# A change to a kernel

A Trainium2 kernel in raw Bass. Each change is traced through the code before it is run; then its result is given, and at the end why.

## The inputs

From the reference program:

~~~python
kernel_name = 'mk_dlrm_tower_d1_rec_r8_c60c62'
~~~

The reference program's inputs, by name, type and shape:

~~~text
r_dense_features: float32 [512, 128]
ids: int32 [512, 26]
tbl_0: float32 [1250, 128]
tbl_1: float32 [1250, 128]
tbl_2: float32 [1000, 128]
tbl_3: float32 [1000, 128]
tbl_4: float32 [1250, 128]
tbl_5: float32 [12500, 128]
tbl_6: float32 [1250, 128]
tbl_7: float32 [1000, 128]
tbl_8: float32 [1250, 128]
tbl_9: float32 [12500, 128]
tbl_10: float32 [1250, 128]
tbl_11: float32 [1000, 128]
tbl_12: float32 [1250, 128]
tbl_13: float32 [12500, 128]
tbl_14: float32 [1000, 128]
tbl_15: float32 [12500, 128]
tbl_16: float32 [12500, 128]
tbl_17: float32 [125000, 128]
tbl_18: float32 [12500, 128]
tbl_19: float32 [1250, 128]
tbl_20: float32 [12500, 128]
tbl_21: float32 [1250, 128]
tbl_22: float32 [1250, 128]
tbl_23: float32 [1250, 128]
tbl_24: float32 [1000, 128]
tbl_25: float32 [1000, 128]
W_top1: float32 [607, 512]
b_top1: float32 [512]
W_top2: float32 [512, 256]
b_top2: float32 [256]
W_top3: float32 [256, 1]
~~~

## The kernel

This version passes the check below.

~~~python
def dlrm_tower(nc, r_dense_features, ids, ids_cols, tables, W_top1, b_top1, W_top2, b_top2, W_top3, out):
    import concourse.bass as bass
    from concourse import mybir
    from contextlib import ExitStack
    fp32 = mybir.dt.float32
    i32 = mybir.dt.int32
    fp16 = mybir.dt.float16
    bf16 = mybir.dt.bfloat16
    fp32r = mybir.dt.float32r
    ALU = mybir.AluOpType
    ACT = mybir.ActivationFunctionType
    P = 128
    B, F = ids.shape
    D = tables[0].shape[1]
    H1, H2 = W_top2.shape
    NT = B // P
    QUAD = 32
    SPG = P // QUAD
    NV = F + 1
    DENSE = F
    GPT = P // SPG
    GPB = 8
    NG = GPT // GPB
    NC = F // SPG
    NK = NC * SPG
    NX = F - NK
    assert NX == 2
    N1 = H1 // P
    N2 = H2 // P
    REPEATS = {DENSE: NV, F - 1: NV + 1}
    PAD = NV + NX
    M = QUAD * (SPG - 1) + PAD
    ONE = QUAD * (SPG - 1) + NV
    HOT = [25, 24, 14, 11, 7, 3]
    HC = 8
    HP = tables[HOT[0]].shape[0] // HC
    assert all(tables[f].shape[0] == HP * HC <= 2048 for f in HOT) and HP <= P
    HS = HP // 16 * 16
    HA = 1
    HV = HC - HA
    LATE_FROM = 1
    LATE = [2]
    HOT = HOT + LATE
    LOADS = 3
    WARM = 10
    NH = len(HOT)
    NF = NH - len(LATE)
    COLD = [f for f in range(F) if f not in HOT or f in LATE]
    SLOTS = [[21, 22, 23, DENSE], [17, 18, 19, 20], [12, 13, 15, 16], [8, 9, 10], [4, 5, 6], [1, 2], [0]]
    NQ = len(SLOTS)
    AFTER = [[], [0], [1], [2, 3], [4, 5], [6]]
    assert len(AFTER) == NF and sum(AFTER, []) == list(range(NQ))
    assert sorted(sum(SLOTS, [f for f in HOT if f not in LATE])) == list(range(NV))
    def slots_of(t, q):
        return [slot for slot in SLOTS[q] if t < LATE_FROM or slot not in LATE]
    def looked_up(k):
        return slice(LATE_FROM * P if HOT[k] in LATE else 0, B)
    def runs(t, q):
        found = []
        for at, slot in enumerate(slots_of(t, q)):
            if found and found[-1][1] + found[-1][2] == slot:
                found[-1][2] += 1
            else:
                found.append([at, slot, 1])
        return found
    with ExitStack() as ctx:
        def sb(name, shape, dt=fp32):
            return ctx.enter_context(nc.sbuf_tensor(name, shape, dt))
        def ps(name, shape):
            return ctx.enter_context(nc.psum_tensor(name, shape, fp32))
        def sem(name):
            return ctx.enter_context(nc.semaphore(name))
        ids_sb = sb("ids_sb", [P, NT, F], i32)
        dense = sb("dense", [P, NT, D])
        emb = sb("emb", [P, 2, len(COLD), D])
        vecT = sb("vecT", [P, B, QUAD])
        pairs = sb("pairs", [P, NC, B])
        w1_pair = sb("w1_pair", [P, NC, H1])
        w1_dense = sb("w1_dense", [P, 2, H1])
        w1_sum = sb("w1_sum", [P, H1])
        w2 = sb("w2", [P, N1, H2])
        w3 = sb("w3", [P, N2])
        b2 = sb("b2", [P, N2])
        h1T = sb("h1T", [P, N1, B])
        h2T = sb("h2T", [P, N2, B])
        y = sb("y", [1, P, NT])
        ones_row = sb("ones_row", [1, B])
        ident = sb("ident", [P, P])
        row_int = sb("row_int", [HP, 1], i32)
        row_of = sb("row_of", [HP, 1])
        hot_ids = sb("hot_ids", [P, LOADS, B], i32)
        hot_rel = sb("hot_rel", [HP, 2, B], fp16)
        hot_far = sb("hot_far", [HP, B], bf16)
        one_hot = sb("one_hot", [HP, 2, HC, B], fp32r)
        hot_tab = sb("hot_tab", [HP, LOADS, HC, D])
        hot_part = sb("hot_part", [HP, 2, 2, HC, D], fp32r)
        filling = sb("filling", [P, 2 + HA])
        tp = [ps(f"tp{i}", [P, 4, P]) for i in range(2)]
        gram = [ps(f"gram{i}", [P, GPB, P]) for i in range(2)]
        mlp = [ps(f"mlp{i}", [P, 4, P]) for i in range(2)]
        ids_in = sem("ids_in")
        dense_in = sem("dense_in")
        gathered = [[sem(f"gathered{t}_{q}") for q in range(NQ)] for t in range(NT)]
        hot_ids_in = [sem(f"hot_ids_in{k}") for k in range(NH)]
        hot_tab_in = [sem(f"hot_tab_in{k}") for k in range(NH)]
        rows_int = sem("rows_int")
        rows_set = sem("rows_set")
        rel_set = sem("rel_set")
        one_hot_dve = sem("one_hot_dve")
        far_set = sem("far_set")
        one_hot_act = sem("one_hot_act")
        high_set = sem("high_set")
        first_high_set = sem("first_high_set")
        filling_set = sem("filling_set")
        low_set = sem("low_set")
        hot_done = sem("hot_done")
        hot_set = sem("hot_set")
        w1_in = sem("w1_in")
        wd_in = sem("wd_in")
        w23_in = sem("w23_in")
        w1_zero = sem("w1_zero")
        gaps_in = sem("gaps_in")
        ones_set = sem("ones_set")
        pads_set = sem("pads_set")
        ident_zero = sem("ident_zero")
        ident_set = sem("ident_set")
        wsum_set = sem("wsum_set")
        transposed = sem("transposed")
        vec_set = sem("vec_set")
        gram_done = sem("gram_done")
        extra_act = sem("extra_act")
        extra_dve = sem("extra_dve")
        pairs_act = sem("pairs_act")
        pairs_dve = sem("pairs_dve")
        mlp1_done = sem("mlp1_done")
        h1_act = sem("h1_act")
        h1_dve = sem("h1_dve")
        mlp2_done = sem("mlp2_done")
        h2_set = sem("h2_set")
        mlp3_done = sem("mlp3_done")
        y_set = sem("y_set")
        y_out = sem("y_out")
        block = ctx.enter_context(nc.Block())
        @block.sync
        def _(sp):
            sp.dma_start(ids_sb[:], ids.rearrange("(p t) f -> p t f", t=NT)).then_inc(ids_in, 16)
            def load_hot(k):
                table = tables[HOT[k]].rearrange("(p c) d -> p c d", c=HC)
                if k >= LOADS:
                    sp.wait_ge(rel_set, k - LOADS + 1)
                col = ids_cols[HOT[k]:HOT[k] + 1, :]
                sp.dma_start(hot_ids[:, k % LOADS, :], col.to_broadcast([P, B])).then_inc(hot_ids_in[k], 16)
                if k >= LOADS:
                    sp.wait_ge(low_set, k - LOADS + 1)
                sp.dma_start(hot_tab[0:HS, k % LOADS], table[0:HS]).then_inc(hot_tab_in[k], 16)
                sp.dma_start(hot_tab[HS:HP, k % LOADS], table[HS:HP]).then_inc(hot_tab_in[k], 16)
            for k in range(LOADS):
                load_hot(k)
            sp.dma_start(dense[:], r_dense_features.rearrange("(p t) d -> p t d", t=NT)).then_inc(dense_in, 16)
            sp.dma_start(w1_dense[:, 0], W_top1[0:D, :]).then_inc(wd_in, 16)
            sp.dma_start(w1_dense[:, 1], W_top1[W_top1.shape[0] - D:, :]).then_inc(wd_in, 16)
            sp.wait_ge(w1_zero, 1)
            row = D + F
            for i in range(NK):
                if i % 5 == 0 and LOADS + i // 5 < NH:
                    load_hot(LOADS + i // 5)
                j, c = i % SPG, i // SPG
                n = F - 1 - i
                sp.dma_start(w1_pair[QUAD * j + i + 1:QUAD * j + F, c, :], W_top1[row:row + n, :]).then_inc(w1_in, 16)
                row += n
            for j in range(SPG):
                sp.dma_start(w1_pair[QUAD * j + DENSE:QUAD * j + DENSE + 1, :, :],
                             W_top1[D + j:D + NK:SPG, :].rearrange("(o c) n -> o c n", o=1)).then_inc(w1_in, 16)
            sp.dma_start(w1_pair[NV:NV + 1, 0:NX, :],
                         W_top1[D + NK:D + F, :].rearrange("(o c) n -> o c n", o=1)).then_inc(w1_in, 16)
            sp.dma_start(w1_pair[NV + 1:NV + 2, 0, :], W_top1[row:row + 1, :]).then_inc(w1_in, 16)
            sp.dma_start(w1_pair[ONE:ONE + 1, NC - 1, :], b_top1.rearrange("(o n) -> o n", o=1)).then_inc(w1_in, 16)
            for j in range(1, SPG):
                gap = slice(QUAD * j + NV, QUAD * (j + 1))
                chunks = NC - 1 if j == SPG - 1 else NC
                sp.dma_start(pairs[gap, 0:chunks, :], w1_pair[gap, 0:chunks, :]).then_inc(gaps_in, 16)
            sp.dma_start(pairs[NV:QUAD, NX:NC, :], w1_pair[NV:QUAD, NX:NC, :]).then_inc(gaps_in, 16)
            sp.dma_start(pairs[PAD:QUAD, 0:NX, :], w1_pair[PAD:QUAD, 0:NX, :]).then_inc(gaps_in, 16)
            sp.dma_start(pairs[ONE + 1:P, NC - 1, :], w1_pair[ONE + 1:P, NC - 1, :]).then_inc(gaps_in, 16)
            sp.wait_ge(ones_set, 1)
            sp.dma_start(pairs[ONE:ONE + 1, NC - 1, :], ones_row[:]).then_inc(gaps_in, 16)
            sp.dma_start(w2[:], W_top2.rearrange("(k p) n -> p k n", p=P)).then_inc(w23_in, 16)
            with nc.allow_non_contiguous_dma(reason="two short columns"):
                sp.dma_start(w3[:], W_top3.rearrange("(k p) o -> p (k o)", p=P)).then_inc(w23_in, 16)
                sp.dma_start(b2[:], b_top2.rearrange("(k p) -> p k", p=P)).then_inc(w23_in, 16)
            sp.wait_ge(y_set, NT)
            sp.dma_start(out.rearrange("(o b) n -> o (b n)", o=1), y[:].rearrange("o p t -> o (p t)")).then_inc(y_out, 16)
            sp.wait_ge(y_out, 16)
        W1_LOADS = NK + SPG + 3
        GAP_LOADS = SPG + 3
        @block.gpsimd
        def _(pool):
            nc.gpsimd.memset(ident[:], 0.0).then_inc(ident_zero, 1)
            pool.wait_ge(ident_zero, 1)
            nc.gpsimd.affine_select(out=ident[:], in_=ident[:], compare_op=ALU.not_equal, fill=1.0,
                                    base=0, pattern=[[-1, P]], channel_multiplier=1).then_inc(ident_set, 1)
            nc.gpsimd.iota(row_int[:], [[0, 1]], base=0, channel_multiplier=-HC).then_inc(rows_int, 1)
            nc.gpsimd.memset(ones_row[:], 1.0).then_inc(ones_set, 1)
            pool.wait_ge(ids_in, 16)
            for t in range(NT):
                for q in range(NQ):
                    if t >= 2:
                        pool.wait_ge(transposed, (t - 2) * NQ + q + 1)
                    for f in slots_of(t, q):
                        if f == DENSE:
                            continue
                        nc.gpsimd.indirect_dma_start(emb[:, t % 2, COLD.index(f), :], None, tables[f],
                                                     bass.IndirectOffsetOnAxis(ids_sb[:, t, f:f + 1], 0)
                                                     ).then_inc(gathered[t][q], 16)
        def hot_psum(k):
            n = (looked_up(k).stop - looked_up(k).start) // P
            if k >= NF:
                return gram[0][:, 0:n, :]
            return gram[k // 2 % 2][:, 4 * (k % 2):4 * (k % 2) + n, :]
        def h1_psum(half):
            return mlp[half][:, 0:2]
        def h2_psum(t, n):
            return tp[1][:, 0] if t == NT - 1 and n else mlp[0][:, 2 + n]
        y_psum = mlp[1][0:1, 2]
        def block_of(t, g, s, rows, first, n):
            return gram[(t * NG + g) % 2][QUAD * s:QUAD * s + rows, first:first + n, s * F:(s + 1) * F]
        def samples(t, g, s, first, n):
            at = t * P + (g * GPB + first) * SPG + s
            return slice(at, at + SPG * (n - 1) + 1, SPG)
        def copy_extra(copy, t, g, s, first, n):
            return copy(pairs[0:PAD, 0:NX, samples(t, g, s, first, n)].rearrange("p c g -> p g c"),
                        block_of(t, g, s, PAD, first, n)[:, :, NK:F])
        def copy_columns(copy, t, g, s, j, first, n):
            return copy(pairs[QUAD * j:QUAD * j + NV, :, samples(t, g, s, first, n)].rearrange("p c g -> p g c"),
                        block_of(t, g, s, NV, first, n)[:, :, j:NK:SPG])
        def pieces(t, g):
            n = GPB // 2 if (t, g) == (NT - 1, NG - 1) else GPB
            return [(first, n) for first in range(0, GPB, n)]
        @block.scalar
        def _(act):
            def relative(k):
                cols = looked_up(k)
                act.wait_ge(hot_ids_in[k], 16)
                if k >= 2:
                    act.wait_ge(one_hot_dve, HV * (k - 1))
                    act.wait_ge(far_set, HA * (k - 1))
                nc.scalar.activation(hot_rel[:, k % 2, cols], hot_ids[0:HP, k % LOADS, cols], ACT.Identity,
                                     bias=row_of[:]).then_inc(rel_set, 1)
            def split_high(k):
                act.wait_ge(hot_tab_in[k], 32)
                if k >= 2:
                    act.wait_ge(hot_done, k - 1)
                chunks = slice(0, HC)
                if k == 0:
                    nc.scalar.copy(hot_part[:, 0, 0, 0:HC // 2], hot_tab[:, 0, 0:HC // 2]).then_inc(first_high_set, 1)
                    chunks = slice(HC // 2, HC)
                nc.scalar.copy(hot_part[:, k % 2, 0, chunks], hot_tab[:, k % LOADS, chunks]).then_inc(high_set, 1)
            def one_hots(k):
                cols = looked_up(k)
                act.wait_ge(rel_set, k + 1)
                for a in range(HA):
                    done = k * HA + a
                    if done > 0:
                        act.wait_ge(one_hot_act, done)
                    nc.scalar.activation(hot_far[:, cols], hot_rel[:, k % 2, cols], ACT.Square,
                                         bias=filling[0:HP, 2 + a:3 + a]).then_inc(far_set, 1)
                    act.wait_ge(far_set, done + 1)
                    nc.scalar.activation(one_hot[:, k % 2, HV + a, cols], hot_far[:, cols], ACT.Relu,
                                         bias=filling[0:HP, 1:2], scale=-1.0).then_inc(one_hot_act, 1)
            def hot_out(k):
                act.wait_ge(hot_done, k + 1)
                for slot in (HOT[k], REPEATS.get(HOT[k])):
                    if slot is not None:
                        last = nc.scalar.copy(vecT[:, looked_up(k), slot], hot_psum(k).rearrange("d t p -> d (t p)"))
                last.then_inc(hot_set, 1)
            def slots_out(t, q):
                act.wait_ge(transposed, t * NQ + q + 1)
                for at, slot, n in runs(t, q):
                    last = nc.scalar.copy(vecT[:, t * P:(t + 1) * P, slot:slot + n].rearrange("p b s -> p s b"),
                                          tp[(t * NQ + q) % 2][:, at:at + n, :])
                for at, slot in enumerate(slots_of(t, q)):
                    if slot in REPEATS:
                        last = nc.scalar.copy(vecT[:, t * P:(t + 1) * P, REPEATS[slot]],
                                              tp[(t * NQ + q) % 2][:, at, :])
                last.then_inc(vec_set, 1)
            def pairs_out(t, g):
                for piece, (first, n) in enumerate(pieces(t, g)):
                    act.wait_ge(gram_done, t * NG + g + 1 + piece)
                    for s in range(2):
                        copy_extra(nc.scalar.copy, t, g, s, first, n).then_inc(extra_act, 1)
                    for j in range(SPG - 1, -1, -1):
                        if j == 0:
                            act.wait_ge(extra_act, 2 * (t * NG + g + 1 + piece))
                        for s in range(2):
                            last = copy_columns(nc.scalar.copy, t, g, s, j, first, n)
                last.then_inc(pairs_act, 1)
            def h1_out(t):
                act.wait_ge(mlp1_done, 2 * t + 1)
                nc.scalar.activation(h1T[:, 0:2, t * P:(t + 1) * P], h1_psum(0), ACT.Relu).then_inc(h1_act, 1)
            def h2_out(t, k):
                act.wait_ge(mlp2_done, N2 * t + k + 1)
                act.wait_ge(w23_in, 48)
                nc.scalar.activation(h2T[:, k, t * P:(t + 1) * P], h2_psum(t, k), ACT.Relu,
                                     bias=b2[:, k:k + 1]).then_inc(h2_set, 1)
            def looked_out(k):
                hot_out(k)
                for q in AFTER[k]:
                    slots_out(0, q)
            act.wait_ge(filling_set, 2 + HA)
            nc.scalar.copy(vecT[:, :, PAD:QUAD], filling[:, 0:1].to_broadcast([P, B, QUAD - PAD])).then_inc(pads_set, 1)
            act.wait_ge(rows_set, 1)
            relative(0)
            split_high(0)
            for k in range(NF):
                one_hots(k)
                if k + 1 < NH:
                    relative(k + 1)
                    split_high(k + 1)
                if k > 0:
                    looked_out(k - 1)
            looked_out(NF - 1)
            for k in range(NF, NH):
                one_hots(k)
            for t in range(1, NT):
                pairs_out(t - 1, 0)
                slots_out(t, 0)
                pairs_out(t - 1, 1)
                slots_out(t, 1)
                pairs_out(t - 1, 2)
                pairs_out(t - 1, 3)
                if t == 1:
                    for k in range(NF, NH):
                        hot_out(k)
                slots_out(t, 2)
                h1_out(t - 1)
                slots_out(t, 3)
                for q in range(4, NQ):
                    slots_out(t, q)
                for k in range(N2):
                    h2_out(t - 1, k)
            for g in range(NG):
                pairs_out(NT - 1, g)
            h1_out(NT - 1)
            for k in range(N2):
                h2_out(NT - 1, k)
        @block.vector
        def _(dve):
            nc.vector.memset(filling[:, 0:1], 0.0).then_inc(filling_set, 1)
            nc.vector.memset(filling[:, 1:2], 1.0).then_inc(filling_set, 1)
            for a in range(HA):
                nc.vector.memset(filling[:, 2 + a:3 + a], -float(HV + a)).then_inc(filling_set, 1)
            dve.wait_ge(rows_int, 1)
            nc.vector.tensor_copy(row_of[:], row_int[:]).then_inc(rows_set, 1)
            nc.vector.memset(w1_pair[:], 0.0).then_inc(w1_zero, 1)
            def one_hots(k):
                dve.wait_ge(rel_set, k + 1)
                if k >= 2:
                    dve.wait_ge(hot_done, k - 1)
                cols = looked_up(k)
                for c in range(HV):
                    nc.vector.tensor_scalar(one_hot[:, k % 2, c, cols], hot_rel[:, k % 2, cols], float(c), None,
                                            ALU.is_equal).then_inc(one_hot_dve, 1)
            def split_low(k):
                if k == 0:
                    dve.wait_ge(first_high_set, 1)
                dve.wait_ge(high_set, k + 1)
                nc.vector.tensor_tensor(hot_part[:, k % 2, 1], hot_tab[:, k % LOADS], hot_part[:, k % 2, 0],
                                        ALU.subtract).then_inc(low_set, 1)
            for k in range(NH):
                if k == NF:
                    dve.wait_ge(wd_in, 32)
                    nc.vector.tensor_tensor(w1_sum[:], w1_dense[:, 0], w1_dense[:, 1], ALU.add).then_inc(wsum_set, 1)
                one_hots(k)
                split_low(k)
            def pairs_out(t, g):
                for piece, (first, n) in enumerate(pieces(t, g)):
                    dve.wait_ge(gram_done, t * NG + g + 1 + piece)
                    for s in range(2, SPG):
                        copy_extra(nc.vector.tensor_copy, t, g, s, first, n).then_inc(extra_dve, 1)
                    for j in range(SPG - 1, -1, -1):
                        if j == 0:
                            dve.wait_ge(extra_dve, 2 * (t * NG + g + 1 + piece))
                        for s in range(2, SPG):
                            last = copy_columns(nc.vector.tensor_copy, t, g, s, j, first, n)
                last.then_inc(pairs_dve, 1)
            def h1_out(t):
                dve.wait_ge(mlp1_done, 2 * (t + 1))
                nc.vector.tensor_scalar_max(h1T[:, 2:4, t * P:(t + 1) * P], h1_psum(1), 0.0).then_inc(h1_dve, 1)
            def y_out_of(t):
                dve.wait_ge(mlp3_done, t + 1)
                nc.vector.tensor_copy(y[:, :, t], y_psum).then_inc(y_set, 1)
            for t in range(NT):
                for g in range(NG):
                    pairs_out(t, g)
                    if t > 0 and g == 0:
                        y_out_of(t - 1)
                h1_out(t)
            y_out_of(NT - 1)
        @block.tensor
        def _(pe):
            def transposes(t, q):
                k = t * NQ + q
                if k >= 2:
                    pe.wait_ge(vec_set, k - 1)
                pe.wait_ge(gathered[t][q], 16 * sum(slot != DENSE for slot in slots_of(t, q)))
                for at, slot in enumerate(slots_of(t, q)):
                    if slot == DENSE and t == 0:
                        pe.wait_ge(dense_in, 16)
                    src = dense[:, t, :] if slot == DENSE else emb[:, t % 2, COLD.index(slot), :]
                    last = nc.tensor.transpose(tp[k % 2][:, at, :], src, ident[:])
                last.then_inc(transposed, 1)
            def look_up(k):
                if k == 0:
                    pe.wait_ge(first_high_set, 1)
                else:
                    pe.wait_ge(high_set, k + 1)
                if k >= 4:
                    pe.wait_ge(hot_set, k - 3)
                if k >= NF:
                    pe.wait_ge(pairs_act, NG - 1)
                    pe.wait_ge(pairs_dve, NG - 1)
                steps = [(part, c) for part in range(2) for c in range(HC)]
                for part, c in steps:
                    if (k, part, c) == (0, 0, HC // 2):
                        pe.wait_ge(high_set, 1)
                    if part == 0 and c < HV:
                        pe.wait_ge(one_hot_dve, HV * k + c + 1)
                    elif part == 0:
                        pe.wait_ge(one_hot_act, HA * k + c - HV + 1)
                    elif c == 0:
                        pe.wait_ge(low_set, k + 1)
                    last = nc.tensor.matmul(hot_psum(k), hot_part[:, k % 2, part, c, :],
                                            one_hot[:, k % 2, c, looked_up(k)],
                                            start=(part, c) == steps[0], stop=(part, c) == steps[-1])
                last.then_inc(hot_done, 1)
            def grams(t, g):
                k = t * NG + g
                pe.wait_ge(vec_set, NQ * (t + 1))
                if k == 0:
                    pe.wait_ge(hot_set, NF)
                    pe.wait_ge(pads_set, 1)
                elif k == NG * LATE_FROM:
                    pe.wait_ge(hot_set, NH)
                if k >= 2:
                    pe.wait_ge(pairs_act, k - 1)
                    pe.wait_ge(pairs_dve, k - 1)
                for i in range(GPB):
                    b0 = t * P + (g * GPB + i) * SPG
                    last = nc.tensor.matmul(gram[k % 2][0:M, i, 0:SPG * F],
                                            vecT[:, b0:b0 + SPG, :].rearrange("p b s -> p (b s)")[:, 0:M],
                                            vecT[:, b0:b0 + SPG, 0:F], start=True, stop=True)
                    if i + 1 in [first + n for first, n in pieces(t, g)]:
                        last.then_inc(gram_done, 1)
            def layer1_dense(t):
                if t > 0:
                    pe.wait_ge(h2_set, N2 * t)
                    pe.wait_ge(y_set, t)
                else:
                    pe.wait_ge(wsum_set, 1)
                    pe.wait_ge(vec_set, 1)
                for n in range(N1):
                    nc.tensor.matmul(h1_psum(n // 2)[:, n % 2], w1_sum[:, n * P:(n + 1) * P],
                                     vecT[:, t * P:(t + 1) * P, DENSE], start=n % 2 == 0, stop=False,
                                     skip_group_check=True)
            def layer1_pairs(t, half):
                if t == 0:
                    pe.wait_ge(gaps_in, 16 * GAP_LOADS)
                    pe.wait_ge(w1_in, 16 * W1_LOADS)
                pe.wait_ge(pairs_act, NG * (t + 1))
                pe.wait_ge(pairs_dve, NG * (t + 1))
                for n in (2 * half, 2 * half + 1):
                    for c in range(NC):
                        last = nc.tensor.matmul(h1_psum(half)[:, n % 2], w1_pair[:, c, n * P:(n + 1) * P],
                                                pairs[:, c, t * P:(t + 1) * P], start=False, stop=c == NC - 1,
                                                skip_group_check=True)
                last.then_inc(mlp1_done, 1)
            def layer2(t, parts):
                if t == 0:
                    pe.wait_ge(w23_in, 48)
                pe.wait_ge(h1_act, t + 1)
                for half in range(2):
                    if half == 1:
                        pe.wait_ge(h1_dve, t + 1)
                    for n in parts:
                        for k in (2 * half, 2 * half + 1):
                            last = nc.tensor.matmul(h2_psum(t, n), w2[:, k, n * P:(n + 1) * P],
                                                    h1T[:, k, t * P:(t + 1) * P],
                                                    start=k == 0, stop=k == N1 - 1)
                        if half == 1 and t == NT - 1:
                            last.then_inc(mlp2_done, 1)
                if t < NT - 1 and N2 - 1 in parts:
                    last.then_inc(mlp2_done, N2)
            def layer3(t):
                for k in range(N2):
                    pe.wait_ge(h2_set, N2 * t + k + 1)
                    last = nc.tensor.matmul(y_psum, w3[:, k:k + 1], h2T[:, k, t * P:(t + 1) * P],
                                            start=k == 0, stop=k == N2 - 1)
                last.then_inc(mlp3_done, 1)
            pe.wait_ge(ident_set, 1)
            for _ in range(WARM):
                nc.tensor.matmul(mlp[1][:, 0], ident[:], ident[:], start=True, stop=True)
            for k in range(NF):
                look_up(k)
                for q in AFTER[k]:
                    transposes(0, q)
            layer1_dense(0)
            for t in range(1, NT):
                grams(t - 1, 0)
                transposes(t, 0)
                if t > 1:
                    layer3(t - 2)
                grams(t - 1, 1)
                grams(t - 1, 2)
                transposes(t, 1)
                grams(t - 1, 3)
                if t > 1:
                    layer1_dense(t - 1)
                else:
                    for k in range(NF, NH):
                        look_up(k)
                transposes(t, 2)
                layer1_pairs(t - 1, 0)
                transposes(t, 3)
                layer1_pairs(t - 1, 1)
                for q in range(4, NQ - 2):
                    transposes(t, q)
                if t < NT - 1:
                    transposes(t, NQ - 2)
                    layer2(t - 1, (0,))
                    transposes(t, NQ - 1)
                    layer2(t - 1, (1,))
                else:
                    layer2(t - 1, (0,))
                    transposes(t, NQ - 2)
                    layer2(t - 1, (1,))
                    transposes(t, NQ - 1)
            for g in range(NG):
                grams(NT - 1, g)
                if g == 0:
                    layer3(NT - 2)
            layer1_dense(NT - 1)
            layer1_pairs(NT - 1, 0)
            layer1_pairs(NT - 1, 1)
            layer2(NT - 1, (0, 1))
            layer3(NT - 1)
def kernel(**inputs):
    import numpy as np
    import concourse.bacc as bacc
    from concourse import mybir
    from concourse.bass_utils import run_bass_kernel_spmd
    nc = bacc.Bacc("TRN2", target_bir_lowering=False, num_devices=1)
    arrays, aps = {}, {}
    for name, value in inputs.items():
        a = np.ascontiguousarray(value)
        arrays[f"in_{name}"] = a
        aps[name] = nc.dram_tensor(f"in_{name}", a.shape, mybir.dt.from_np(a.dtype), kind="ExternalInput").ap()
    batch, features = inputs["ids"].shape
    cols = np.ascontiguousarray(np.asarray(inputs["ids"]).reshape(128, batch // 128, features)
                                .transpose(2, 1, 0).reshape(features, batch))
    arrays["in_ids_cols"] = cols
    ids_cols = nc.dram_tensor("in_ids_cols", cols.shape, mybir.dt.from_np(cols.dtype), kind="ExternalInput").ap()
    out = nc.dram_tensor("out_y", (batch, 1), mybir.dt.float32, kind="ExternalOutput").ap()
    dlrm_tower(nc, aps["r_dense_features"], aps["ids"], ids_cols, [aps[f"tbl_{f}"] for f in range(features)],
               aps["W_top1"], aps["b_top1"], aps["W_top2"], aps["b_top2"], aps["W_top3"], out)
    return run_bass_kernel_spmd(nc, [arrays], core_ids=[0]).results[0]["out_y"]
~~~

## The check

Each version is built for the chip and then run in the instruction-level simulator with its race detector on. The run must end, and the outputs must be finite and agree with the reference within bounds. A version can fail by a data race, a semaphore race, a deadlock, NaN or inf, wrong values, a read of memory that it has not written, or a refusal by the build. The simulator fills memory that was never written with NaN and refuses most reads of bytes that still belong to an earlier tile.

## Change 1, to the kernel above

~~~diff
--- before.py
+++ after.py
@@ -236,6 +236,8 @@
         def pieces(t, g):
             n = GPB // 2 if (t, g) == (NT - 1, NG - 1) else GPB
             return [(first, n) for first in range(0, GPB, n)]
+        def act_samples(t, g, piece):
+            return 3 if len(pieces(t, g)) == 2 and piece == 0 else 2
         @block.scalar
         def _(act):
             def relative(k):
@@ -284,14 +286,17 @@
                                               tp[(t * NQ + q) % 2][:, at, :])
                 last.then_inc(vec_set, 1)
             def pairs_out(t, g):
+                copied = 2 * (t * NG + g)
                 for piece, (first, n) in enumerate(pieces(t, g)):
+                    mine = range(0, act_samples(t, g, piece))
+                    copied += len(mine)
                     act.wait_ge(gram_done, t * NG + g + 1 + piece)
-                    for s in range(2):
+                    for s in mine:
                         copy_extra(nc.scalar.copy, t, g, s, first, n).then_inc(extra_act, 1)
                     for j in range(SPG - 1, -1, -1):
                         if j == 0:
-                            act.wait_ge(extra_act, 2 * (t * NG + g + 1 + piece))
-                        for s in range(2):
+                            act.wait_ge(extra_act, copied)
+                        for s in mine:
                             last = copy_columns(nc.scalar.copy, t, g, s, j, first, n)
                 last.then_inc(pairs_act, 1)
             def h1_out(t):
@@ -373,14 +378,17 @@
                 one_hots(k)
                 split_low(k)
             def pairs_out(t, g):
+                copied = 2 * (t * NG + g)
                 for piece, (first, n) in enumerate(pieces(t, g)):
+                    mine = range(act_samples(t, g, piece), SPG)
+                    copied += len(mine)
                     dve.wait_ge(gram_done, t * NG + g + 1 + piece)
-                    for s in range(2, SPG):
+                    for s in mine:
                         copy_extra(nc.vector.tensor_copy, t, g, s, first, n).then_inc(extra_dve, 1)
                     for j in range(SPG - 1, -1, -1):
                         if j == 0:
-                            dve.wait_ge(extra_dve, 2 * (t * NG + g + 1 + piece))
-                        for s in range(2, SPG):
+                            dve.wait_ge(extra_dve, copied)
+                        for s in mine:
                             last = copy_columns(nc.vector.tensor_copy, t, g, s, j, first, n)
                 last.then_inc(pairs_dve, 1)
             def h1_out(t):
~~~

### Trace

1. The diff, hunk by hunk.
 - Hunk 1 adds `act_samples(t, g, piece)`, which returns 3 or 2. It touches no memory.
 - Hunk 2 (ACT `pairs_out`): the sample loop becomes `mine = range(0, act_samples(...))`, and the `extra_act` threshold becomes a running `copied`. It touches `gram`, `pairs` and `extra_act`.
 - Hunk 3 (DVE `pairs_out`): `mine = range(act_samples(...), SPG)`, with the threshold on `extra_dve` likewise running. It touches `gram`, `pairs` and `extra_dve`.

2. Constants. The names used (HOT up to 25, DENSE = F) and the assertion on SLOTS with HOT give F = 26. Then SPG = 4, NV = 27, GPT = 32, GPB = 8, NG = 4, NC = 6, NK = 24, NX = 2, PAD = 29, M = 96 + 29 = 125. A `gram` tensor is [128, 8, 128] fp32, which is 4096 bytes per partition or two banks: i = 0..3 in the first, i = 4..7 in the second.

3. Which calls change? `pieces(t, g)` has length 2 only for (NT-1, NG-1), where n = 4 gives (0, 4) and (4, 4). Every other call has one piece (0, 8), so `act_samples` returns 2, ACT has s = 0, 1 and DVE has s = 2, 3, as before. In the last group, piece 0 gives ACT s = 0, 1, 2 and DVE s = 3. Piece 1 gives ACT 0, 1 and DVE 2, 3. Every (piece, s) is copied exactly once: 4 + 4 sets, none missing and none twice.

4. `extra_act` values. Let k = t*NG + g.
 - First trip, k = 0: `copied` starts at 0 and becomes 2. Two increments are issued, and the wait is for 2.
 - Middle trip, k = 5: it starts at 10 and waits for 12; the increments of groups 0 to 5 total 12.
 - Last trip, K = NT*NG - 1: it starts at 2K, which earlier groups produced. Piece 0 adds 3 and waits for 2K + 3. Piece 1 adds 2 and waits for 2K + 5. The total issued is 2K + 5.

 Each threshold is reached by increments placed earlier in the same queue and equals their exact number, so it can neither be missed nor pass early.

5. `extra_dve` values. The last trip starts at 2K. Piece 0 adds 1 (s = 3) and waits for 2K + 1; piece 1 adds 2 and waits for 2K + 3. Under the old formula piece 0 would have waited for 2K + 2 with only 2K + 1 produced; the running count avoids that hang. No other line waits on either extra semaphore, so the unequal totals upset nobody.

6. Could the j = 0 copy collide with the extra copy of the same sample? `copy_extra` writes `pairs[0:29, 0:2, ...]`, and j = 0 writes `pairs[0:27, :, ...]`. They overlap on rows 0 to 26, chunks 0 and 1, and the j = 0 copy must land last. For s = 2 in piece 0 both now run on ACT, and the wait for 2K + 3 covers the third extra copy. For s = 3 both run on DVE under 2K + 1. The j = 3, 2, 1 copies write rows from 96, 64 and 32, apart from rows 0 to 28. The order holds.

7. Do the two engines write common `pairs` bytes? `samples` starts at t*P + (g*8 + first)*4 + s and steps by 4. In the last group, with first = 0, ACT's s = 2 covers offsets 98, 102, 106, 110 within the batch tile, and DVE's s = 3 covers 99 to 111. With first = 4, DVE's s = 2 covers 114, 118, 122, 126. All are disjoint, also when DVE runs ahead into piece 1.

8. PSUM conflicts between readers. The Trainium skill's PSUM page says two engines collide on one bank and quadrant, reads against reads included, while different quadrants may be accessed together. `block_of` takes partitions 32*s to 32*s + 28 at most, inside quadrant s. In piece 0 ACT reads quadrants 0, 1, 2 of the first bank and DVE quadrant 3. In piece 1 they use 0, 1 against 2, 3 of the second bank. If DVE is already on quadrant 2 of piece 1 while ACT is on quadrant 2 of piece 0, the banks differ.

9. PE against the readers. `gram_done` is incremented after i = 3 and after i = 7, so piece 0 waits for K + 1 and piece 1 for K + 2; PE then writes only the second bank while piece 0 is read. Bank reuse: `grams` K waits for both `pairs_act` and `pairs_dve` at K - 1, which cover group K - 2 on both engines. The new ACT reader of quadrant 2 also waits on `gram_done`, so it follows the matmul writes. After K no line writes that `gram` tensor.

10. Completion to PE. `last.then_inc(pairs_act, 1)` sits outside the piece loop, so it lands on piece 1's j = 0, s = 1 copy. ACT's piece 0 s = 2 copies lie earlier in that queue; the skill calls the ScalarE and VectorE queues strict FIFO. DVE's last is j = 0, s = 3 of piece 1. Neither `mine` is ever empty, so `last` is bound. `layer1_pairs` waits for NG*NT on both, so no new piece is left unawaited.

11. Legality of the new ACT operand. `nc.scalar.copy` reads fp32 PSUM from partition 64 with 27 or 29 rows and writes fp32 SBUF from 0, 32, 64 or 96. ScalarE may read PSUM and write SBUF, and 4-byte starts are aligned. The columns 52 to 77 of each 128-wide block were written by the matmul into `0:SPG*F` = 104, and rows 64 to 92 fall under M = 125, so every byte read is fresh.

12. Weighing. Only the last group's first half changes hands. The riskiest new access is ACT's read of quadrant 2 with its overlapping writes to rows 0 to 26 of `pairs`; `act.wait_ge(extra_act, copied)` and the `gram_done` wait close it. No fault emerges, so the version is expected to pass.

Verdict before the run: it passes the check (chance of passing: 96 in 100).

### Result

The version passed the check.

## Why change 1 passed

A near version failed with a data race:

~~~text
PsumBankConflict: PSUM bank conflict (core 0): Activation READ(gram1) and the earlier DVE READ(gram1) both use PSUM bank 4, partitions 64-95, and nothing orders them: the earlier instruction is DVE instruction #224 and engine Activation is only synchronized with DVE instructions through #208.
Prior Instruction I-1074 : DVE TensorCopy out=[dt.float32@pairs_set+98786:[[3072, 27], [4, 4], [512, 6]]] in=[dt.float32@gram1_set+65589:[[1024, 27], [128, 4], [4, 6]]] 
Current Instruction I-761 : ACT TensorCopy out=[dt.float32@pairs_set+295394:[[3072, 27], [4, 4], [512, 6]]] in=[dt.float32@gram1_set+65591:[[1024, 27], [128, 4], [4, 6]]] 
~~~

From that version to this one:

~~~diff
--- before.py
+++ after.py
@@ -234,9 +234,9 @@
             return copy(pairs[QUAD * j:QUAD * j + NV, :, samples(t, g, s, first, n)].rearrange("p c g -> p g c"),
                         block_of(t, g, s, NV, first, n)[:, :, j:NK:SPG])
-        def act_samples(t, g, j):
-            return 3 if (t, g) == (NT - 1, NG - 1) and j >= 3 else 2
         def pieces(t, g):
             n = GPB // 2 if (t, g) == (NT - 1, NG - 1) else GPB
             return [(first, n) for first in range(0, GPB, n)]
+        def act_samples(t, g, piece):
+            return 3 if len(pieces(t, g)) == 2 and piece == 0 else 2
         @block.scalar
         def _(act):
@@ -287,12 +287,15 @@
                 last.then_inc(vec_set, 1)
             def pairs_out(t, g):
+                copied = 2 * (t * NG + g)
                 for piece, (first, n) in enumerate(pieces(t, g)):
+                    mine = range(0, act_samples(t, g, piece))
+                    copied += len(mine)
                     act.wait_ge(gram_done, t * NG + g + 1 + piece)
-                    for s in range(2):
+                    for s in mine:
                         copy_extra(nc.scalar.copy, t, g, s, first, n).then_inc(extra_act, 1)
                     for j in range(SPG - 1, -1, -1):
                         if j == 0:
-                            act.wait_ge(extra_act, 2 * (t * NG + g + 1 + piece))
-                        for s in range(act_samples(t, g, j)):
+                            act.wait_ge(extra_act, copied)
+                        for s in mine:
                             last = copy_columns(nc.scalar.copy, t, g, s, j, first, n)
                 last.then_inc(pairs_act, 1)
@@ -376,12 +379,15 @@
                 split_low(k)
             def pairs_out(t, g):
+                copied = 2 * (t * NG + g)
                 for piece, (first, n) in enumerate(pieces(t, g)):
+                    mine = range(act_samples(t, g, piece), SPG)
+                    copied += len(mine)
                     dve.wait_ge(gram_done, t * NG + g + 1 + piece)
-                    for s in range(2, SPG):
+                    for s in mine:
                         copy_extra(nc.vector.tensor_copy, t, g, s, first, n).then_inc(extra_dve, 1)
                     for j in range(SPG - 1, -1, -1):
                         if j == 0:
-                            dve.wait_ge(extra_dve, 2 * (t * NG + g + 1 + piece))
-                        for s in range(act_samples(t, g, j), SPG):
+                            dve.wait_ge(extra_dve, copied)
+                        for s in mine:
                             last = copy_columns(nc.vector.tensor_copy, t, g, s, j, first, n)
                 last.then_inc(pairs_dve, 1)
~~~

The easiest place to break is ACT's new read of quadrant 2 (partitions 64-95) in the last group. The deciding rule, from the message and the skill's PSUM page, is that two engines may not touch one bank and quadrant unordered, reads included.

Here `act_samples(t, g, piece)` does not depend on `j`. `for s in mine` governs both the extra and the column copies, so in piece 0 ACT takes all of s = 2 and DVE only s = 3. In piece 1 DVE regains s = 2, but in the tensor's second bank. ACT's first read follows DVE's older reads of that bank through `pe.wait_ge(pairs_dve, k - 1)` and `gram_done`.

The near version chose by `j`: ACT took s = 2 at j = 3, while DVE kept its extra copy and j = 2, 1, 0. The message fits. Past 64 rows of 1024, 65589 leaves 53 = 52 + 1, DVE's s = 2, j = 1; 65591 leaves 55 = 52 + 3, ACT's s = 2, j = 3. Both start at i = 0, so both lie in piece 0's bank, with no wait between them.

The unequal split also needs `copied`: the old threshold would ask DVE for 2K + 2 after only 2K + 1 increments (not run).

On a chip. No chip run of this version is shown, and a pass in the simulator leaves that open.

The trace in hindsight. The forecast was right. Step 8 decided it: quadrants 0, 1, 2 for ACT against 3 for DVE in piece 0, and a different bank when DVE takes quadrant 2 in piece 1. Step 9 supplies the order against older readers and PE. Steps 4 and 5 recount correctly: 2K + 3 and 2K + 5 for ACT, 2K + 1 and 2K + 3 for DVE. Step 7's offsets agree with the message, whose `out` offsets 98786 and 295394 leave 482 = 3 * 128 + 98 past 32 and 96 rows of 3072. The pass settles, in the simulator, the doubts over bank sharing, the thresholds and the overlapping `pairs` rows.

To carry over. When PSUM evacuation is rebalanced between ScalarE and VectorE, check that every read of one bank and quadrant stays on one engine or is ordered by a wait, and recount each semaphore threshold for the unequal shares.
